# A change to a kernel

A Trainium2 kernel in raw Bass. Each change is traced through the code before it is run; then its result is given, and at the end why.

## The inputs

From the reference program:

~~~python
kernel_name = 'mk_conv_preact_d4_conv_nhwc128_r4_915453'
~~~

The reference program's inputs, by name, type and shape:

~~~text
x: float32 [16, 28, 28, 32]
L0_conv_w_qkv: float32 [32, 96]
L0_conv_b_qkv: float32 [96]
L0_conv_w_proj: float32 [32, 32]
L0_conv_b_proj: float32 [32]
L1_conv_w1: float32 [4, 8, 8]
L1_conv_dw: float32 [3, 3, 1, 32]
L1_conv_in_proj_w: float32 [64, 32]
L1_conv_conv1d_w: float32 [32, 3]
L1_conv_conv1d_b: float32 [32]
L1_conv_x_proj_w: float32 [24, 32]
L1_conv_dt_proj_w: float32 [32, 8]
L1_conv_dt_proj_b: float32 [32]
L1_conv_A_log: float32 [32, 8]
L1_conv_D_param: float32 [32]
L1_conv_out_proj_w: float32 [32, 32]
L1_conv_gamma: float32 [32]
L1_conv_beta: float32 [32]
L1_conv_w2: float32 [4, 8, 8]
L1_conv_wout: float32 [4, 8, 8]
L2_conv_Wa1: float32 [32, 16]
L2_conv_ba1: float32 [16]
L2_conv_Wa2: float32 [32, 16]
L2_conv_ba2: float32 [16]
L2_conv_Wb1: float32 [32, 16]
L2_conv_bb1: float32 [16]
L2_conv_Wb2: float32 [32, 16]
L2_conv_bb2: float32 [16]
L2_conv_ln2_g: float32 [16]
L2_conv_ln2_b: float32 [16]
L2_conv_Wg: float32 [32, 32]
L2_conv_bg: float32 [32]
L2_conv_Wz: float32 [16, 32]
L2_conv_bz: float32 [32]
L3_conv_Wix: float32 [32, 32]
L3_conv_Wim: float32 [32, 32]
L3_conv_Wfx: float32 [32, 32]
L3_conv_Wfm: float32 [32, 32]
L3_conv_Wcx: float32 [32, 32]
L3_conv_Wcm: float32 [32, 32]
L3_conv_Wox: float32 [32, 32]
L3_conv_Wom: float32 [32, 32]
L3_conv_bi: float32 [1, 32]
L3_conv_bf: float32 [1, 32]
L3_conv_bc: float32 [1, 32]
L3_conv_bo: float32 [1, 32]
~~~

## The kernel

This version passes the check below. Parts that the changes do not touch are left out, as marked.

~~~python
import numpy as np
import concourse.bass as bass
from concourse import mybir
from contextlib import ExitStack
F32 = mybir.dt.float32
BF16 = mybir.dt.bfloat16
ALU = mybir.AluOpType
ACT = mybir.ActivationFunctionType
AX = mybir.AxisListType
P = 128
B, H, W, C = 16, 28, 28, 32
G = P // C
J = B // G
T = H * W
N = J * T
SP = 7
LP = T // SP
WS = 7
WT = WS * WS
WP = 64
NH, HD = 4, 8
NW = W // WS
ST = WS * W
NS = N // ST
R, DS = 8, 8
C2 = 16
HT = T // 2
EPS = 1e-5
SCALE = HD ** -0.5
(U_Q, U_K, U_V, U_P, U_A, U_B, U_G, U_X, U_M) = (0, 1, 2, 3, 4, 5, 6, 7, 11)
(U_Z, U_X2, U_WO, U_OUT, U_U, U_CV, U_DL, NU) = (15, 16, 17, 18, 19, 22, 31, 32)
def build(nc, a, out):
    ctx = ExitStack()
    with ctx:
        def sb(name, shape, stack=ctx, dtype=F32):
            return stack.enter_context(nc.sbuf_tensor(name, shape, dtype))
        def sem(name):
            return ctx.enter_context(nc.semaphore(name))
        X = sb("X", [P, N])
        XN = sb("XN", [P, J * 30 * 30])
        BD = sb("BD", [P, NU, P])
        WBC = sb("WBC", [P, 2, 3 * C])
        sel = sb("sel", [3 * C, DS, P], ctx, BF16)
        ident = sb("ident", [P, P])
        bd = sb("bd", [P, G])
        m16 = sb("m16", [P, 16])
        mask8 = sb("mask8", [P, NH])
        m8 = sb("m8", [P, 8])
        maskz = sb("maskz", [P, G])
        WZ = sb("WZ", [P, 2, P])
        VB = sb("VB", [P, P])
        BL = sb("BL", [3, G, C])
        half3 = sb("half3", [3, 1])
        BAB = sb("BAB", [P, 2, C])
        epsc = sb("epsc", [P, 1])
        vec = sb("vec", [P, 16])
        (V_BQ, V_BK, V_BV, V_BP, V_CB, V_DTB, V_D, V_GA, V_BE, V_BG, V_BZ, V_LG, V_BQS, V_BZF, V_BO) = range(15)
        lnb = sb("lnb", [C2, 1])
        Aneg = sb("Aneg", [P, DS])
        W4 = sb("W4", [P, NU, C])
        wzraw = sb("wzraw", [P, C])
        wzs = sb("wzs", [P, C])
# ... lines 63 to 66 left out
        pairs = [ctx.enter_context(nc.psum_tensor(f"pair{i}", [P, 2, 512], F32)) for i in range(4)]
        banks = [pairs[i // 2][:, i % 2, :] for i in range(8)]
        TRB = 5
        setup = ExitStack()
        NB = sb("NB", [P, 18, C], setup)
        TB = sb("TB", [P, 18, C], setup)
        W8 = sb("W8", [P, 3, 8], setup)
        W8X = sb("W8X", [P, C], setup)
        DW = sb("DW", [P, 9], setup)
        C1 = sb("C1", [P, 3], setup)
        AL = sb("AL", [P, DS], setup)
        AE = sb("AE", [P, DS], setup)
        WIN = sb("WIN", [P, 1, C], setup)
# ... lines 80 to 82 left out
        XT = sb("XT", [P, J, G, SP, C], raw)
        XS = sb("XS", [P, J, SP, G, C], raw)
# ... lines 85 to 93 left out
        PT = sb("PT", [P, 2, 2, 2, P], att)
        AO = sb("AO", [P, 2, ST], att)
# ... lines 96 to 101 left out
        NA = 4
        S1 = sb("S1", [P, T + 2], ssm)
        DL = sb("DL", [P, 2, T], ssm)
# ... lines 105 to 108 left out
        NHC = 4
# ... lines 110 to 112 left out
        US = sb("US", [P, J, T], ssm)
        ZS = sb("ZS", [P, J, T], ssm)
        X2 = sb("X2", [P, J, T], ssm)
        YA = sb("YA", [P, 2, T], ssm)
        DU = sb("DU", [P, T], ssm)
# ... lines 118 to 126 left out
        XR = sb("XR", [P, 2, H, J, 32], tri)
# ... lines 128 to 133 left out
        ZT = sb("ZT", [P, 14 * P], tri)
        Gt = sb("Gt", [P, J, T], tri)
        Y = sb("Y", [P, J, T], tri)
# ... lines 137 to 139 left out
        gates = sb("gates", [P, 2, 5, 112], rec)
        hst = sb("hst", [P, 2, 112], rec)
        prods = sb("prods", [P, 2, 112], rec)
# ... lines 143 to 156 left out
        s_hf = sem("s_hf")
# ... lines 158 to 162 left out
        s_xn = sem("s_xn")
        def sems(names):
            return [sem(n) for n in names.split()]
        qk_d, v_r, s_r, t_r, av_r, pj_r, q_r, k_r, exp_r, ring_r = sems("qk_d v_r s_r t_r av_r pj_r q_r k_r exp_r ring_r")
        xw_r, km_r, pn_r, max_r, sub_r, sum_r, rec_r, ao_r, x1_r = sems("xw_r km_r pn_r max_r sub_r sum_r rec_r ao_r x1_r")
        PRODUCTS = "conv x2 u z delta xB xC out var wout".split()
        p_ = {n: sem("p_" + n) for n in PRODUCTS + ["B", "C"]}
        c_ = {n: sem("c_" + n) for n in PRODUCTS}
        a_e, a_u, a_l, a_w, a_da, a_rs = sems("a_e a_u a_l a_w a_da a_rs")
        v_b, v_s, v_c, v_cc, v_dl, v_du, v_y1, v_y2, v_nt1 = sems("v_b v_s v_c v_cc v_dl v_du v_y1 v_y2 v_nt1")
        g_ya, g_ml, g_cw, g_mid, g_low, g_nt0, g_nt2, s1z = sems("g_ya g_ml g_cw g_mid g_low g_nt0 g_nt2 s1z")
        t_pr, t_g, t_z, t_t, t_o, t_sg, t_gd, t_za, t_q, t_r1, t_r2 = sems("t_pr t_g t_z t_t t_o t_sg t_gd t_za t_q t_r1 t_r2")
        t_te, t_xr, t_p1, t_zc, t_c, t_v, t_n, t_y, t_x3, t_pp, t_zz = sems("t_te t_xr t_p1 t_zc t_c t_v t_n t_y t_x3 t_pp t_zz")
        r_z, r_zo, r_t, r_x, r_g, r_go, r_th = sems("r_z r_zo r_t r_x r_g r_go r_th")
        r_in, r_1, r_c, r_h, r_te, r_o = sems("r_in r_1 r_c r_h r_te r_o")
        s_out = [sem("s_out0"), sem("s_out1")]
        block = ctx.enter_context(nc.Block())
        def strip(s):
            return bass.ds(s * ST, ST)
        def windows(ap):
            return ap.rearrange("p (r w c) -> p w r c", r=WS, w=NW)
        def bcast(ap, axis, n):
            ap = ap.unsqueeze(axis)
            shape = list(ap.shape)
            shape[axis] = n
            return ap.broadcast_to(shape)
        def flat(buf):
            return buf[:, :, :].rearrange("p b t -> p (b t)")
        def evac_in(eng, q):
            n, stop = 4 * q, 4 * q + 4
            while n < stop:
                j, s = divmod(n, SP)
                m = min(stop - n, SP - s)
                src = banks[q][:, LP * (n % 4):LP * (n % 4 + m)].rearrange("p (s t) -> p s t", s=m)
                dst = X[:, T * j:T * j + T].rearrange("p (t s) -> p s t", s=SP)[:, s:s + m]
                ins = (eng.activation(dst, src, ACT.Copy) if eng is nc.scalar else eng.tensor_copy(dst, src))
                n += m
            ins.then_inc(s_ev, 1)
        def halves(ap):
            return ap.rearrange("p (h t) -> p h t", h=2)
        PAIR = dict(B=0, C=1, conv=2, u=2, delta=2, xC=2, xB=3, wout=3, out=3, var=3, z=3, x2=3)
        def result(name):
            return pairs[PAIR[name]][:, :, 0:HT]
        FACTORS = (0, 1, 4, 5)
        LAST = (6, 7, 2, 3)
        def take_z(eng, g, columns):
            first = 4 - 4 * (g % 2)
            for b in columns:
                dst = Zc[32 * b:32 * b + H, :, C2 * g:C2 * g + C2].rearrange("p j c -> p c j")
                src = banks[first + b][32 * b:32 * b + H, 0:448].rearrange("p (c j) -> p c j", c=C2)
                ins = eng.activation(dst, src, ACT.Copy) if eng is nc.scalar else eng.tensor_copy(dst, src)
            return ins
        def parts(i):
            return [b if 0 <= b < J else None for b in (i + 2, i + 1, i, i - 1, i - 2)]
        def upper(ap):
            return ap.bitcast(BF16).rearrange("p (t two) -> p t two", two=2)[:, :, 1]
        SSM_STEPS = range(-2, J + 2)
        def rep(dram, off, rows, cols, stride):
            return bass.AP(dram.tensor, off, [[0, G], [stride, rows], [1, cols]])
        loads = {}
        def load(eng, dst, src, stage=1):
            s = s_wp if eng is nc.gpsimd else s_w[stage]
            eng.dma_start(dst, src).then_inc(s, 16)
            loads[s.name] = loads.get(s.name, 0) + 1
        def col(eng, k, name, off=0, stage=1):
            load(eng, vec[:, k:k + 1], bass.AP(a[name].tensor, off, [[0, G], [1, C], [1, 1]]), stage)
        def loaded(eng, stage):
            for s in (s_w[stage], s_wp)[0:2 - min(stage, 1)]:
                eng.wait_ge(s, 16 * loads[s.name])
        @block.sync
        def _(eng):
# ... lines 234 to 257 left out
            def w4(u, name, cols=C, stride=C, c0=0):
                load(eng, W4[:, u, c0:c0 + cols], rep(a[name], 0, C, cols, stride), 2)
# ... lines 260 to 263 left out
            for k, m in enumerate("oifc"):
                w4(U_X + k, f"L3_conv_W{m}x")
                w4(U_M + k, f"L3_conv_W{m}m")
            load(eng, wzraw[:, :], bass.AP(a["L2_conv_Wz"].tensor, 0, [[0, 8], [C, C2], [1, C]]), 2)
            with nc.allow_non_contiguous_dma(reason="small per-channel vectors"):
                col(eng, V_BG, "L2_conv_bg", stage=2)
                col(eng, V_BO, "L3_conv_bo", stage=2)
                load(eng, vec[:, V_LG:V_LG + 1], bass.AP(a["L2_conv_ln2_g"].tensor, 0, [[0, 8], [1, C2], [1, 1]]), 2)
            for k, m in enumerate(("ba1", "ba2", "bb1", "bb2")):
                load(eng, BAB[:, k // 2, C2 * (k % 2):C2 * (k % 2) + C2], bass.AP(a["L2_conv_" + m].tensor, 0, [[0, P], [1, C2]]), 2)
            for k, m in enumerate("ifc"):
                load(eng, BL[k:k + 1, :, :], bass.AP(a["L3_conv_b" + m].tensor, 0, [[0, 1], [0, G], [1, C]]), 2)
            ov = out.rearrange("b h w c -> (b h w c)").rearrange("(r p c) -> p r c", p=112, c=C)
            def store(t, par):
                eng.wait_ge(r_o, t + 1)
                eng.dma_start(ov[:, bass.ds(t * 4, 4), :], Os[:, par]).then_inc(s_out[par], 16)
            with eng.Fori(0, H // 2) as it:
                store(it * 2, 0)
                store(it * 2 + 1, 1)
            for p_ in range(2):
                eng.wait_ge(s_out[p_], 16 * (H // 2))
        @block.gpsimd
        def _(eng):
            eng.memset(NB[:, 16:18, :], 0.0).then_inc(s_z0, 1)
            eng.memset(ident[:, :], 0.0).then_inc(s_mk, 1)
            for m in (bd, m16, m8):
                eng.memset(m[:, :], 1.0).then_inc(s_mk, 1)
            eng.wait_ge(s_mk, 4)
            eng.affine_select(out=ident[:, :], in_=ident[:, :], compare_op=ALU.not_equal, fill=1.0,
                              base=0, pattern=[[-1, P]], channel_multiplier=1).then_inc(s_mk, 1)
            for m, w, n in ((bd, 32, G), (m16, 8, 16), (m8, 16, 8)):
                eng.affine_select(out=m[:, :], in_=m[:, :], compare_op=ALU.is_ge, fill=0.0,
                                  base=0, pattern=[[-w, n]], channel_multiplier=1).then_inc(s_mk, 1)
            eng.memset(half3[:, :], 0.5).then_inc(s_hf, 1)
            eng.wait_ge(s_hf, 1)
            eng.affine_select(out=half3[:, :], in_=half3[:, :], compare_op=ALU.not_equal, fill=1.0,
                              base=-2, pattern=[[0, 1]], channel_multiplier=1).then_inc(s_hf, 1)
            eng.wait_ge(s_mk, 8)
            for m, w, n in ((bd, 32, G), (m16, 8, 16), (m8, 16, 8)):
                eng.affine_select(out=m[:, :], in_=m[:, :], compare_op=ALU.is_ge, fill=0.0,
                                  base=w - 1, pattern=[[w, n]], channel_multiplier=-1).then_inc(s_mk, 1)
            with nc.allow_non_contiguous_dma(reason="small per-channel vectors"):
                for k in range(3):
                    col(eng, V_BQ + k, "L0_conv_b_qkv", C * k, stage=0)
                col(eng, V_BP, "L0_conv_b_proj", stage=0)
            eng.wait_ge(s_ev, 8)
# ... lines 310 to 312 left out
            def pool_att(s, par):
# ... lines 314 to 330 left out
                if cur:
                    for g in range(G):
                        eng.wait_ge(rec_r, 4 * s + g + 1)
                        pg = Pr[:, par, g, :, 0:WT]
                        eng.tensor_tensor(pg, pg, bcast(rc[:, g, :], 2, WT), ALU.mult).then_inc(pn_r, 1)
            for s in (-1, 0, 1, 2):
                pool_att(s, s % 2)
# ... lines 338 to 345 left out
            def pool_ssm(i):
                f, k, c, m, w = parts(i)
                def add(n):
                    if c is None:
                        return
                    eng.wait_ge(v_c, DS * c + n + 1)
                    if n > 1:
                        eng.wait_ge(g_ya, (DS - 1) * c + n - 1)
                    y = YA[:, c % 2, :]
                    eng.tensor_tensor(y, y, hC[:, n % NHC, :], ALU.add).then_inc(g_ya, 1)
                def split(s, name):
                    if k is None:
                        return
                    eng.wait_ge(c_[name], k + 1)
                    two, one = BCf[0:2 * C, k % 2, s, :], BCf[0:C, k % 2, s, :]
                    eng.tensor_tensor(two, two, upper(two), ALU.subtract).then_inc(g_mid, 1)
                    eng.wait_ge(g_mid, 2 * k + s + 1)
                    eng.tensor_tensor(one, one, upper(one), ALU.subtract).then_inc(g_low, 1)
                if w is not None and w < J - 1:
                    eng.wait_ge(v_nt1, w + 1)
# ... lines 366 to 404 left out
        def _(eng):
            chain = [0]
            def link(ins):
                chain[0] += 1
                ins.then_inc(s_a, 1)
                eng.wait_ge(s_a, chain[0])
# ... lines 411 to 416 left out
            def gn(layer):
                eng.wait_ge(s_mv, layer + 1)
                if layer:
                    eng.wait_ge(s_xn, J * layer)
                link(eng.activation(lnv[:, :], mv[:, :, 1], ACT.Ln, bias=epsc[:, 0:1]))
                eng.activation(rstd[:, :], lnv[:, :], ACT.Exp, scale=-0.5).then_inc(s_rs, 1)
            gn(0)
            loaded(eng, 0)
            eng.wait_ge(s_mk2, 2)
            def act_att(s, par):
# ... lines 427 to 431 left out
                if nxt:
# ... lines 433 to 435 left out
                    eng.activation(Qw[:, np_, :, 0:WT].rearrange("p w (r c) -> p w r c", r=WS),
                                   windows(banks[4][:, 0:ST]), ACT.Identity,
                                   bias=vec[:, V_BQS:V_BQS + 1], scale=SCALE).then_inc(q_r, 1)
                    if not fixed or s >= 1:
                        eng.wait_ge(km_r, s)
                    eng.activation(Ks[:, np_].rearrange("p w (r c) -> p w r c", r=WS),
                                   windows(banks[4][:, ST:2 * ST]), ACT.Identity,
                                   bias=vec[:, V_BK:V_BK + 1]).then_inc(k_r, 1)
                for g in range(G):
                    if prv:
# ... lines 446 to 480 left out
            def act_ssm(i):
                f, k, c, m, w = parts(i)
                q = None if k is None else k % 2
                def decays(*states):
                    if c is None:
                        return
                    for n in states:
                        if DS * c + n >= NA:
                            eng.wait_ge(v_s, DS * c + n - NA + 1)
                        eng.activation(dA[:, n % NA, :], DL[:, c % 2, :], ACT.Exp, scale=Aneg[:, n:n + 1]).then_inc(a_da, 1)
                if c is not None:
                    eng.wait_ge(v_dl, c + 1)
                decays(0, 1)
                if k is not None:
# ... lines 495 to 497 left out
                    eng.activation(halves(sp[:, SP_E, :]), result("delta"), ACT.Abs, bias=vec[:, V_DTB:V_DTB + 1])
                    eng.activation(halves(sp[:, SP_M, :]), result("delta"), ACT.Relu, bias=vec[:, V_DTB:V_DTB + 1]).then_inc(c_["delta"], 1)
                    for s, name in enumerate(("xB", "xC")):
                        eng.wait_ge(p_[name], k + 1)
# ... lines 502 to 504 left out
                if k is not None:
                    eng.wait_ge(c_["delta"], k + 1)
                    eng.activation(sp[:, SP_E, :], sp[:, SP_E, :], ACT.Exp, scale=-1.0).then_inc(a_e, 1)
                decays(2, 3)
                if k is not None:
                    eng.wait_ge(a_e, k + 1)
                    eng.activation(sp[:, SP_U, :], sp[:, SP_E, :], ACT.Identity, bias=1.0).then_inc(a_u, 1)
                if m is not None:
                    eng.wait_ge(p_["out"], m + 1)
# ... lines 514 to 522 left out
                if m is not None:
                    eng.wait_ge(p_["var"], m + 1)
                    eng.activation(halves(lv[:, :]), result("var"), ACT.Ln, bias=epsc[:, 0:1]).then_inc(c_["var"], 1)
                if k is not None:
                    eng.wait_ge(a_l, k + 1)
                    eng.activation(sp[:, SP_W, :], sp[:, SP_L, :], ACT.Exp, scale=-1.0).then_inc(a_w, 1)
                if m is not None:
                    eng.wait_ge(c_["var"], m + 1)
                    eng.activation(rs[:, :], lv[:, :], ACT.Exp, scale=-0.5).then_inc(a_rs, 1)
                decays(6, 7)
                if f is not None:
# ... lines 534 to 539 left out
                    eng.wait_ge(p_["u"], f + 1)
                    eng.activation(halves(US[:, f, :]), result("u"), ACT.Silu, bias=vec[:, V_CB:V_CB + 1]).then_inc(c_["u"], 1)
                    eng.wait_ge(p_["z"], f + 1)
                    eng.activation(halves(ZS[:, f, :]), result("z"), ACT.Silu).then_inc(c_["z"], 1)
# ... lines 544 to 550 left out
            for n in range(14):
# ... lines 552 to 555 left out
                if 3 <= n < 11:
                    m = n - 3
                    eng.wait_ge(t_g, m + 1)
                    eng.activation(flat(Gt)[:, m * HT:(m + 1) * HT], banks[2 + m % 2][:, 0:HT], ACT.Sigmoid,
                                   bias=vec[:, V_BG:V_BG + 1]).then_inc(t_gd, 1)
            for g in range(G):
                eng.wait_ge(t_z, g + 1)
# ... lines 563 to 568 left out
            eng.wait_ge(t_v, G)
            eng.activation(zst[:, 2], zst[:, 1], ACT.Ln, bias=epsc[:, 0:1], scale=1.0 / C2).then_inc(t_r1, 1)
            eng.wait_ge(t_r1, 1)
            eng.activation(zst[:, 3], zst[:, 2], ACT.Exp, scale=-0.5).then_inc(t_r2, 1)
            for n in range(4):
                eng.wait_ge(t_t, n + 1)
                m = min(4, 14 - 4 * n) * P
                eng.activation(ZT[:, 512 * n:512 * n + m], banks[4 + n % 2][:, 0:m], ACT.Copy).then_inc(t_te, 1)
            gn(3)
            def act_step(t, par):
                eng.wait_ge(r_z, t + 1)
                if not isinstance(t, int) or t >= 2:
                    eng.wait_ge(r_h, t - 1)
                eng.activation(gates[:, par, 1:4].rearrange("p k n -> p (k n)"), banks[par][:, 0:336], ACT.Tanh).then_inc(r_g, 1)
                eng.wait_ge(r_zo, t + 1)
                eng.activation(gates[:, par, 0, :], banks[6 + par][:, 0:112], ACT.Tanh, bias=vec[:, V_BO:V_BO + 1]).then_inc(r_go, 1)
                eng.wait_ge(r_c, t + 1)
                eng.activation(tcn[:, :], gates[:, 1 - par, 4, :], ACT.Tanh, scale=0.5).then_inc(r_th, 1)
            act_step(0, 0)
            act_step(1, 1)
            with eng.Fori(1, H // 2) as it:
                act_step(it * 2, 0)
                act_step(it * 2 + 1, 1)
        @block.tensor
        def _(eng):
            eng.wait_ge(s_mk, 11)
# ... lines 595 to 603 left out
            def pe_att(s, par):
# ... lines 605 to 628 left out
                if nxt:
# ... lines 630 to 635 left out
                    eng.matmul(banks[4][:, 0:ST], BD[:, U_Q, :], XN[:, strip(s + 1)], start=True, stop=True)
                    eng.matmul(banks[4][:, ST:2 * ST], BD[:, U_K, :], XN[:, strip(s + 1)], start=True, stop=True).then_inc(qk_d, 1)
                def project():
                    eng.wait_ge(ao_r, s - 1)
                    if nxt:
                        eng.wait_ge(k_r, s + 2)
                    elif s > NS:
                        eng.wait_ge(x1_r, NS - 1)
                    eng.matmul(banks[4][:, 0:ST], BD[:, U_P, :], AO[:, par, :], start=True, stop=True).then_inc(pj_r, 1)
                last = fixed and s == NS
                base = 6 * (s - 1) + 4 - (2 if last else 0)
                def transposes(g):
                    eng.wait_ge(pn_r, 4 * (s - 1) + g + 1)
                    if g == 0:
                        eng.wait_ge(ring_r, base if last else base - 2)
                    elif g == 1:
                        eng.wait_ge(ring_r, base)
                    else:
                        eng.wait_ge(ring_r, base + g - 1)
                    bk = banks[5 + (par + 1 + g) % 2]
                    for k in range(4):
# ... lines 657 to 659 left out
                def av(g):
                    eng.wait_ge(ring_r, base + g + 1)
                    if g == 0 and (not fixed or s >= 2):
                        eng.wait_ge(ao_r, s - 1)
                    for w in range(NW):
                        for e in range(2):
                            ins = eng.matmul(banks[7][C * g:C * g + C, WT * w:WT * w + WT], Vst[:, np_, w, g, e, :],
                                             PT[:, g % 2, w // 2, e, 64 * (w % 2):64 * (w % 2) + WT],
                                             start=(e == 0), stop=(e == 1))
                    ins.then_inc(av_r, 1)
# ... lines 670 to 688 left out
                if nxt:
                    eng.wait_ge(xw_r, s + 2)
                    if prv:
                        eng.wait_ge(ring_r, base + 3)
                    for w in range(NW):
                        ins = eng.matmul(banks[5 + (par + 1) % 2][:, P * w:P * w + P], xw[:, np_, w].rearrange("p u k -> p (u k)"),
# ... lines 695 to 707 left out
            def claim(name):
                last = [n for n in order if PAIR[n] == PAIR[name]]
                if last:
                    eng.wait_ge(c_[last[-1]], order.count(last[-1]))
                order.append(name)
            def product(name, w, rhs):
                claim(name)
                for h in range(2):
                    ins = eng.matmul(result(name)[0:w.shape[-1], h, :], w, rhs[:, HT * h:HT * h + HT], start=True, stop=True)
                ins.then_inc(p_[name], 1)
# ... lines 718 to 720 left out
                def spread(name, n):
                    if c is None or n < 0:
                        return
                    s = "BC".index(name)
                    eng.wait_ge(g_low, 2 * c + s + 1)
                    eng.wait_ge((v_b, v_c)[s], DS * c + n)
                    for h in range(2):
                        ins = eng.matmul(result(name)[:, h, :], sel[:, n, :], upper(BCf[:, c % 2, s, HT * h:HT * h + HT]),
                                         start=True, stop=True)
                    ins.then_inc(p_[name], 1)
# ... lines 731 to 743 left out
                def inner(first, last):
                    if f is None:
                        return
                    if first == 0:
                        eng.wait_ge(c_["conv"], f + 1)
                        claim("u")
                    for n in range(first, last):
                        h, tap = divmod(n, 3)
                        ins = eng.matmul(result("u")[:, h, :], BD[:, U_U + tap, :], S1[:, HT * h + tap:HT * h + tap + HT],
                                         start=(tap == 0), stop=(tap == 2))
                    if last == 6:
                        ins.then_inc(p_["u"], 1)
                def slot(n):
                    spread("B", n)
                    spread("C", n - 1)
# ... lines 759 to 803 left out
            for n in range(14):
# ... lines 805 to 815 left out
                if 3 <= n < 11:
# ... lines 817 to 819 left out
                    eng.matmul(banks[2 + m % 2][:, 0:HT].rearrange("p (y x) -> p y x", x=W), BD[:, U_G, :],
                               XR[:, 0, 14 * (m % 2):14 * (m % 2) + 14, m // 2, 0:W], start=True, stop=True).then_inc(t_g, 1)
            eng.wait_ge(t_sg, 14)
            for g in range(G):
# ... lines 824 to 844 left out
            for n in range(8):
                q, par = n % 4, n // 4
                m = min(4, 14 - 4 * q) * P
                eng.wait_ge(t_te, q + 1)
                if n >= 4:
                    eng.wait_ge(t_y, n - 3)
                eng.matmul(banks[LAST[n % 4]][:, 0:m], WZ[:, par, :], ZT[:, 512 * q:512 * q + m],
                           start=True, stop=True).then_inc(t_o, 1)
            def residual(q):
                if q >= 2:
                    eng.wait_ge(r_te, q - 1)
                for k in range(4):
                    ins = eng.transpose(banks[2 + q % 2][0:112, P * k:P * k + P], X[:, 112 * (4 * q + k):112 * (4 * q + k) + 112], ident[:, :])
                ins.then_inc(r_x, 1)
            def biases(t, par):
                if not isinstance(t, int) or t >= 2:
                    eng.wait_ge(r_g, t - 1)
                eng.matmul(banks[par][:, 0:336].rearrange("p (k n) -> p k n", k=3), BL[:, :, :].rearrange("k g c -> k (g c)"),
                           bcast(ident[0:3, 0:3], 2, 112), start=True, stop=False, skip_group_check=True)
            def inputs(t, par):
                if not isinstance(t, int) or t >= 2:
                    biases(t, par)
                zb = banks[par]
                xt = XN[:, 0:N].rearrange("p (b t) -> p b t", b=J)[:, :, bass.ds(t * W, W)]
                if not isinstance(t, int) or t >= 2:
                    eng.wait_ge(r_go, t - 1)
                for k in range(1, 4):
                    eng.matmul(zb[:, 112 * k - 112:112 * k].rearrange("p (b n) -> p b n", b=J), BD[:, U_X + k, :], xt,
                               start=False, stop=False, skip_group_check=True)
                eng.matmul(banks[6 + par][:, 0:112].rearrange("p (b n) -> p b n", b=J), BD[:, U_X, :], xt,
                           start=True, stop=False, skip_group_check=True)
            def recur(t, par):
                zb = banks[par]
                if not isinstance(t, int) or t >= 1:
                    eng.wait_ge(r_h, t)
                else:
                    eng.wait_ge(r_in, 1)
                for k in range(1, 4):
                    ins = eng.matmul(zb[:, 112 * k - 112:112 * k], BD[:, U_M + k, :], hst[:, 1 - par, :], start=False, stop=True,
                                     skip_group_check=True)
                ins.then_inc(r_z, 1)
                eng.matmul(banks[6 + par][:, 0:112], BD[:, U_M, :], hst[:, 1 - par, :], start=False, stop=True,
                           skip_group_check=True).then_inc(r_zo, 1)
            def turn(t, par):
                eng.wait_ge(r_h, t + 1)
                if not isinstance(t, int) or t >= 2:
                    eng.wait_ge(r_o, t - 1)
                eng.transpose(banks[4 + par][0:112, 0:P], hst[:, par, :], ident[:, :]).then_inc(r_t, 1)
            biases(0, 0)
            biases(1, 1)
            eng.wait_ge(s_xn, 4 * J)
            inputs(0, 0)
            recur(0, 0)
            residual(0)
            inputs(1, 1)
            for t in range(1, 7):
                recur(t, t % 2)
                residual(t)
                turn(t - 1, 1 - t % 2)
                inputs(t + 1, 1 - t % 2)
            with eng.Fori(3, H // 2 - 1) as it:
                recur(it * 2 + 1, 1)
                turn(it * 2, 0)
                inputs(it * 2 + 2, 0)
                recur(it * 2 + 2, 0)
                turn(it * 2 + 1, 1)
                inputs(it * 2 + 3, 1)
            recur(H - 1, 1)
            turn(H - 2, 0)
            turn(H - 1, 1)
        @block.vector
        def _(eng):
            chain = [0]
            def link(ins):
                chain[0] += 1
                ins.then_inc(s_v, 1)
                eng.wait_ge(s_v, chain[0])
# ... lines 922 to 928 left out
            def column_stats(j):
                for h in range(2):
                    ins = eng.bn_stats(stats[:, j, h, :], X[:, T * j + HT * h:T * j + HT * h + HT])
                return ins
            def gn_stats(layer, first=0):
                if layer:
                    eng.wait_ge(s_xn, J * layer)
                for j in range(first, J):
                    ins = column_stats(j)
                link(ins)
                for j in range(J):
                    ins = eng.bn_aggr(mv[:, j, :], stats[:, j].rearrange("p h s -> p (h s)"))
                ins.then_inc(s_mv, 1)
                eng.wait_ge(s_mv, layer + 1)
            def gn_apply(layer, dst):
                eng.wait_ge(s_rs, layer + 1)
                for j in range(J):
                    src = X[:, T * j:T * j + T]
                    d = dst(j)
                    if len(d.shape) == 3:
                        src = src.rearrange("p (y x) -> p y x", y=H)
                    eng.tensor_scalar(d, src, mv[:, j, 0:1], rstd[:, j:j + 1], ALU.subtract, ALU.mult).then_inc(s_xn, 1)
            eng.wait_ge(s_ev, 8)
            gn_stats(0)
            eng.wait_ge(s_mk, 11)
            loaded(eng, 0)
            def spread_weights(u0, u1):
                return eng.tensor_tensor(BD[:, u0:u1, :].rearrange("p u (g c) -> p u g c", g=G), bcast(W4[:, u0:u1, :], 2, G),
                                         bcast(bcast(bd[:, :], 1, u1 - u0), 3, C), ALU.mult)
            eng.tensor_scalar(vec[:, V_BQS:V_BQS + 1], vec[:, V_BQ:V_BQ + 1], SCALE, None, ALU.mult)
            eng.tensor_reduce(mask8[:, :], m16[:, :].rearrange("p (g h) -> p h g", g=G), AX.X, ALU.add)
            spread_weights(U_Q, U_P + 1)
            gn_apply(0, lambda j: XN[:, T * j:T * j + T])
            loaded(eng, 1)
            eng.wait_ge(s_hf, 2)
            link(eng.tensor_tensor(maskz[:, :], m8[:, 0:4], m8[:, 4:8], ALU.add))
            for k, dst in ((0, W8X[:, :]), (1, NB[:, 1, :]), (2, NB[:, 2, :])):
                ins = eng.tensor_tensor(dst.rearrange("p (h i) -> p h i", h=4), bcast(W8[:, k, :], 1, 4), bcast(mask8[:, :], 2, 8), ALU.mult)
            link(ins)
            for k in range(3):
                eng.tensor_scalar(NB[:, 4 + k, :], WIN[:, 0, :], C1[:, k:k + 1], None, ALU.mult)
            for k in range(9):
                ins = eng.tensor_scalar(NB[:, 7 + k, :], W8X[:, :], DW[:, k:k + 1], None, ALU.mult)
            link(ins)
            link(eng.transpose(TB[:, :, :].rearrange("p u c -> p (u c)"), NB[:, :, :].rearrange("p u c -> p (u c)")))
            assert chain[0] == TRB
            link(eng.tensor_reduce(omean[:, :], TB[:, 3, :], AX.X, ALU.add))
            link(eng.tensor_scalar(omean[:, :], omean[:, :], 1.0 / C, None, ALU.mult))
            link(eng.tensor_scalar(TB[:, 3, :], TB[:, 3, :], omean[:, 0:1], None, ALU.subtract))
# ... lines 978 to 994 left out
            def dve_att(s, par):
# ... lines 996 to 1000 left out
                if cur:
                    for part in range(2):
# ... lines 1003 to 1007 left out
                        for g in groups:
# ... lines 1009 to 1011 left out
                            eng.tensor_tensor(Ts[:, g, :, :], banks[g][:, 0:392].rearrange("p (m k) -> p m k", k=WT),
                                              bcast(mx[:, g, :], 2, WT), ALU.subtract).then_inc(sub_r, 1)
                if prv2:
                    eng.wait_ge(pj_r, s - 1)
                    xs = X[:, strip(s - 2)]
                    eng.scalar_tensor_tensor(xs, banks[4][:, 0:ST], vec[:, V_BP:V_BP + 1], xs, ALU.add, ALU.add).then_inc(x1_r, 1)
                if cur:
                    for g in range(G):
# ... lines 1020 to 1026 left out
                if prv:
                    eng.wait_ge(av_r, 4 * s)
                    eng.tensor_scalar(windows(AO[:, np_, :]), banks[7][:, 0:ST].rearrange("p (w r c) -> p w r c", w=NW, r=WS),
                                      vec[:, V_BV:V_BV + 1], None, ALU.add).then_inc(ao_r, 1)
            for s in (0, 1, 2):
                dve_att(s, s % 2)
# ... lines 1033 to 1038 left out
                    for j in ((0, 1), (2,))[s - 15]:
                        eng.wait_ge(x1_r, NS // J * (j + 1))
                        column_stats(j)
            eng.wait_ge(x1_r, NS)
            gn_stats(1, first=J - 1)
            eng.wait_ge(s_bd, 1)
            img = XN[:, :].rearrange("p (b y x) -> p b y x", b=J, y=30)
            gn_apply(1, lambda j: img[:, j, 1:29, 1:29])
            loaded(eng, 2)
            eng.tensor_scalar(W4[:, U_X:U_X + 3, :], W4[:, U_X:U_X + 3, :], 0.5, None, ALU.mult)
            eng.tensor_scalar(W4[:, U_M:U_M + 3, :], W4[:, U_M:U_M + 3, :], 0.25, None, ALU.mult)
            eng.tensor_scalar(W4[:, U_M + 3, :], W4[:, U_M + 3, :], 0.5, None, ALU.mult)
            eng.tensor_scalar(vec[:, V_BO:V_BO + 1], vec[:, V_BO:V_BO + 1], 0.5, None, ALU.mult)
            link(eng.tensor_scalar(BL[:, :, :], BL[:, :, :], half3[:, 0:1], None, ALU.mult))
            spread_weights(U_A, U_Z)
            eng.memset(WZ[:, :, :], 0.0)
            link(eng.tensor_scalar(wzs[:, :], wzraw[:, :], vec[:, V_LG:V_LG + 1], None, ALU.mult))
            for par in range(2):
                rows = slice(64 * par, 64 * par + 64)
                eng.tensor_tensor(WZ[rows, par].rearrange("p (g c) -> p g c", g=G), bcast(wzs[rows], 1, G), bcast(maskz[rows], 2, C), ALU.mult)
            def dve_ssm(i):
                f, k, c, m, w = parts(i)
                def times_b(n):
                    eng.wait_ge(p_["B"], DS * c + n + 1)
                    eng.wait_ge(v_du, c + 1)
                    if DS * c + n >= 2:
                        eng.wait_ge(v_s, DS * c + n - 1)
                    eng.tensor_tensor(halves(dBu[:, n % 2, :]), halves(DU[:, :]), result("B"), ALU.mult).then_inc(v_b, 1)
                def scan(n):
                    eng.wait_ge(v_b, DS * c + n + 1)
                    eng.wait_ge(a_da, DS * c + n + 1)
                    if DS * c + n >= 2:
                        eng.wait_ge(v_c, DS * c + n - 1)
                    eng.tensor_tensor_scan(Hs[:, n % 2, :], dA[:, n % NA, :], dBu[:, n % 2, :], 0.0, ALU.mult, ALU.add).then_inc(v_s, 1)
                def times_c(n):
                    eng.wait_ge(p_["C"], DS * c + n + 1)
                    eng.wait_ge(v_s, DS * c + n + 1)
                    if n == 0:
                        dst = YA[:, c % 2, :]
                    else:
                        dst = hC[:, n % NHC, :]
                        before = (DS - 1) * c + n - NHC if n > NHC else (DS - 1) * c + min(n - NHC, 0)
                        if before > 0:
                            eng.wait_ge(g_ya, before)
                    eng.tensor_tensor(halves(dst), halves(Hs[:, n % 2, :]), result("C"), ALU.mult).then_inc(v_c, 1)
                def slot(n):
                    if c is not None:
                        times_b(n)
                        if n:
                            times_c(n - 1)
                        scan(n)
# ... lines 1090 to 1108 left out
                if m is not None:
                    eng.wait_ge(g_ya, (DS - 1) * (m + 1))
                    if m:
                        eng.wait_ge(v_y2, m)
                    eng.scalar_tensor_tensor(y1[:, :], US[:, m, :], vec[:, V_D:V_D + 1], YA[:, m % 2, :], ALU.mult, ALU.add).then_inc(v_y1, 1)
                    eng.wait_ge(v_y1, m + 1)
                    if m:
# ... lines 1116 to 1120 left out
                if k is not None:
                    eng.wait_ge(a_u, k + 1)
                    eng.scalar_tensor_tensor(sp[:, SP_C, :], sp[:, SP_U, :], 1.0, sp[:, SP_E, :], ALU.subtract, ALU.subtract).then_inc(v_cc, 1)
                if w is not None:
                    eng.wait_ge(p_["wout"], w + 1)
# ... lines 1126 to 1131 left out
                if k is not None:
                    eng.wait_ge(g_ml, k + 1)
                    eng.wait_ge(g_cw, k + 1)
                    if k >= 2:
                        eng.wait_ge(a_da, DS * (k - 1))
                    eng.tensor_tensor(DL[:, k % 2, :], sp[:, SP_M, :], sp[:, SP_C, :], ALU.subtract).then_inc(v_dl, 1)
                if k is not None:
                    eng.wait_ge(v_dl, k + 1)
# ... lines 1140 to 1150 left out
            for n in range(14):
# ... lines 1152 to 1154 left out
                eng.tensor_tensor(p1[:, n % 4].rearrange("p (m c) -> p m c", m=16), banks[FACTORS[n % 4]][:, :].rearrange("p (m c) -> p m c", m=16),
                                  bcast(BAB[:, n // 7, :], 1, 16), ALU.add).then_inc(t_p1, 1)
            for s in range(G + 1):
                if s < G:
# ... lines 1159 to 1164 left out
                    link(eng.tensor_reduce(zst[:, 0, g, :], zg, AX.X, ALU.add))
                    eng.scalar_tensor_tensor(zg, bcast(zst[:, 0, g, :], 2, C2), -1.0 / C2, zg, ALU.mult, ALU.add).then_inc(t_c, 1)
                if s:
                    g = s - 1
# ... lines 1169 to 1172 left out
            for q in range(4):
                cols = slice(8 * q, min(8 * q + 8, H))
                zq = Zc[:, cols, :].rearrange("p j (g c) -> p j g c", g=G)
                eng.tensor_tensor(zq, zq, bcast(zst[:, 3, :, cols].rearrange("p g j -> p j g"), 3, C2), ALU.mult).then_inc(t_n, 1)
            eng.wait_ge(t_gd, 8)
            for n in range(8):
# ... lines 1179 to 1184 left out
                Yj, Gj = [m[:, :, :, js].rearrange("p b i j -> p j b i") for m in (Yv, Gv)]
                eng.scalar_tensor_tensor(Yj, src, vec[:, V_BZF:V_BZF + 1], Gj, ALU.add, ALU.mult).then_inc(t_y, 1)
            eng.memset(hst[:, :, :], 0.0)
            eng.memset(gates[:, 0, 4, :], 0.0).then_inc(r_in, 1)
            eng.wait_ge(t_y, 8)
            for j in range(J):
                xs = X[:, T * j:T * j + T]
# ... lines 1192 to 1197 left out
            gn_apply(3, lambda j: XN[:, T * j:T * j + T])
            eng.wait_ge(r_in, 1)
            Rv = Rt[:, :, :].rearrange("p (g m) c -> p m g c", g=G)
            def output(t, par):
                eng.wait_ge(r_t, t + 1)
                if isinstance(t, int) and t < 7:
                    eng.wait_ge(r_te, t + 1)
                if not isinstance(t, int) or t >= 2:
                    eng.wait_ge(s_out[par], (t - par) * 8)
                eng.scalar_tensor_tensor(Os[:, par].rearrange("p g c -> p (g c)"), banks[4 + par][0:112, 0:P], 0.5,
                                         Rt[:, bass.ds(t * 4, 4), :].rearrange("p g c -> p (g c)"), ALU.mult, ALU.add).then_inc(r_o, 1)
            def dve_step(t, par):
                eng.wait_ge(r_g, t + 1)
                eng.scalar_tensor_tensor(prods[:, :, :], gates[:, par, 1:3, :], 1.0, gates[:, par, 3:5, :],
                                         ALU.add, ALU.mult).then_inc(r_1, 1)
                eng.wait_ge(r_1, t + 1)
                eng.scalar_tensor_tensor(gates[:, 1 - par, 4, :], prods[:, 1, :], 0.5, prods[:, 0, :],
                                         ALU.mult, ALU.add).then_inc(r_c, 1)
                if not isinstance(t, int) or t >= 1:
                    output(t - 1, 1 - par)
                eng.wait_ge(r_go, t + 1)
                eng.wait_ge(r_th, t + 1)
                eng.scalar_tensor_tensor(hst[:, par, :], gates[:, par, 0, :], 1.0, tcn[:, :], ALU.add, ALU.mult).then_inc(r_h, 1)
            for t in range(8):
                dve_step(t, t % 2)
                if t < 7:
                    eng.wait_ge(r_x, t + 1)
                    eng.tensor_copy(Rv[:, 4 * t:4 * t + 4], banks[2 + t % 2][0:112, :].rearrange("p (m g c) -> p m g c", m=4, g=G)).then_inc(r_te, 1)
            with eng.Fori(4, H // 2) as it:
                dve_step(it * 2, 0)
                dve_step(it * 2 + 1, 1)
            output(H - 1, 1)
_INS = ['x', 'L0_conv_w_qkv', 'L0_conv_b_qkv', 'L0_conv_w_proj', 'L0_conv_b_proj', 'L1_conv_w1', 'L1_conv_dw',
        'L1_conv_in_proj_w', 'L1_conv_conv1d_w', 'L1_conv_conv1d_b', 'L1_conv_x_proj_w', 'L1_conv_dt_proj_w',
        'L1_conv_dt_proj_b', 'L1_conv_A_log', 'L1_conv_D_param', 'L1_conv_out_proj_w', 'L1_conv_gamma', 'L1_conv_beta',
        'L1_conv_w2', 'L1_conv_wout', 'L2_conv_Wa1', 'L2_conv_ba1', 'L2_conv_Wa2', 'L2_conv_ba2', 'L2_conv_Wb1',
        'L2_conv_bb1', 'L2_conv_Wb2', 'L2_conv_bb2', 'L2_conv_ln2_g', 'L2_conv_ln2_b', 'L2_conv_Wg', 'L2_conv_bg',
        'L2_conv_Wz', 'L2_conv_bz', 'L3_conv_Wix', 'L3_conv_Wim', 'L3_conv_Wfx', 'L3_conv_Wfm', 'L3_conv_Wcx',
        'L3_conv_Wcm', 'L3_conv_Wox', 'L3_conv_Wom', 'L3_conv_bi', 'L3_conv_bf', 'L3_conv_bc', 'L3_conv_bo']
def kernel(**inputs):
# ... lines 1238 to 1241 left out
    for name in _INS:
        v = np.ascontiguousarray(inputs[name])
        arrays[f"in_{name}"] = v
        aps[name] = nc.dram_tensor(f"in_{name}", v.shape, mybir.dt.from_np(v.dtype), kind="ExternalInput").ap()
    out = nc.dram_tensor("out", (B, H, W, C), F32, kind="ExternalOutput").ap()
# ... lines 1247 to 1250 left out
~~~

## The check

Each version is built for the chip and then run in the instruction-level simulator with its race detector on. The run must end, and the outputs must be finite and agree with the reference within bounds. A version can fail by a data race, a semaphore race, a deadlock, NaN or inf, wrong values, a read of memory that it has not written, or a refusal by the build. The simulator fills memory that was never written with NaN and refuses most reads of bytes that still belong to an earlier tile.

## Change 1, to the kernel above

~~~diff
--- before.py
+++ after.py
@@ -49,8 +49,8 @@
         maskz = sb("maskz", [P, G])
         WZ = sb("WZ", [P, 2, P])
         VB = sb("VB", [P, P])
-        BL = sb("BL", [3, G, C])
-        half3 = sb("half3", [3, 1])
+        BL = sb("BL", [3 * C, G, C])
+        pick = sb("pick", [3 * C, 3, 112], ctx, BF16)
         BAB = sb("BAB", [P, 2, C])
         epsc = sb("epsc", [P, 1])
         vec = sb("vec", [P, 16])
@@ -173,8 +173,8 @@
         g_ya, g_ml, g_cw, g_mid, g_low, g_nt0, g_nt2, s1z = sems("g_ya g_ml g_cw g_mid g_low g_nt0 g_nt2 s1z")
         t_pr, t_g, t_z, t_t, t_o, t_sg, t_gd, t_za, t_q, t_r1, t_r2 = sems("t_pr t_g t_z t_t t_o t_sg t_gd t_za t_q t_r1 t_r2")
         t_te, t_xr, t_p1, t_zc, t_c, t_v, t_n, t_y, t_x3, t_pp, t_zz = sems("t_te t_xr t_p1 t_zc t_c t_v t_n t_y t_x3 t_pp t_zz")
-        r_z, r_zo, r_t, r_x, r_g, r_go, r_th = sems("r_z r_zo r_t r_x r_g r_go r_th")
-        r_in, r_1, r_c, r_h, r_te, r_o = sems("r_in r_1 r_c r_h r_te r_o")
+        r_z, r_zc, r_zo, r_t, r_x, r_g, r_gc, r_go, r_th = sems("r_z r_zc r_zo r_t r_x r_g r_gc r_go r_th")
+        r_in, r_1, r_2, r_c, r_h, r_te, r_o = sems("r_in r_1 r_2 r_c r_h r_te r_o")
         s_out = [sem("s_out0"), sem("s_out1")]
         block = ctx.enter_context(nc.Block())
         def strip(s):
@@ -271,8 +271,11 @@
                 load(eng, vec[:, V_LG:V_LG + 1], bass.AP(a["L2_conv_ln2_g"].tensor, 0, [[0, 8], [1, C2], [1, 1]]), 2)
             for k, m in enumerate(("ba1", "ba2", "bb1", "bb2")):
                 load(eng, BAB[:, k // 2, C2 * (k % 2):C2 * (k % 2) + C2], bass.AP(a["L2_conv_" + m].tensor, 0, [[0, P], [1, C2]]), 2)
+            eng.wait_ge(s_hf, 1)
             for k, m in enumerate("ifc"):
-                load(eng, BL[k:k + 1, :, :], bass.AP(a["L3_conv_b" + m].tensor, 0, [[0, 1], [0, G], [1, C]]), 2)
+                for piece in range(3):
+                    row = C * piece + k
+                    load(eng, BL[row:row + 1, :, :], bass.AP(a["L3_conv_b" + m].tensor, 0, [[0, 1], [0, G], [1, C]]), 2)
             ov = out.rearrange("b h w c -> (b h w c)").rearrange("(r p c) -> p r c", p=112, c=C)
             def store(t, par):
                 eng.wait_ge(r_o, t + 1)
@@ -294,10 +297,7 @@
             for m, w, n in ((bd, 32, G), (m16, 8, 16), (m8, 16, 8)):
                 eng.affine_select(out=m[:, :], in_=m[:, :], compare_op=ALU.is_ge, fill=0.0,
                                   base=0, pattern=[[-w, n]], channel_multiplier=1).then_inc(s_mk, 1)
-            eng.memset(half3[:, :], 0.5).then_inc(s_hf, 1)
-            eng.wait_ge(s_hf, 1)
-            eng.affine_select(out=half3[:, :], in_=half3[:, :], compare_op=ALU.not_equal, fill=1.0,
-                              base=-2, pattern=[[0, 1]], channel_multiplier=1).then_inc(s_hf, 1)
+            eng.memset(BL[:, :, :], 0.0).then_inc(s_hf, 1)
             eng.wait_ge(s_mk, 8)
             for m, w, n in ((bd, 32, G), (m16, 8, 16), (m8, 16, 8)):
                 eng.affine_select(out=m[:, :], in_=m[:, :], compare_op=ALU.is_ge, fill=0.0,
@@ -579,9 +579,11 @@
                 eng.wait_ge(r_z, t + 1)
                 if not isinstance(t, int) or t >= 2:
                     eng.wait_ge(r_h, t - 1)
-                eng.activation(gates[:, par, 1:4].rearrange("p k n -> p (k n)"), banks[par][:, 0:336], ACT.Tanh).then_inc(r_g, 1)
+                eng.activation(gates[:, par, 1:3].rearrange("p k n -> p (k n)"), banks[par][:, 0:224], ACT.Tanh, scale=0.5).then_inc(r_g, 1)
+                eng.wait_ge(r_zc, t + 1)
+                eng.activation(gates[:, par, 3, :], banks[2 + par][:, 0:112], ACT.Tanh).then_inc(r_gc, 1)
                 eng.wait_ge(r_zo, t + 1)
-                eng.activation(gates[:, par, 0, :], banks[6 + par][:, 0:112], ACT.Tanh, bias=vec[:, V_BO:V_BO + 1]).then_inc(r_go, 1)
+                eng.activation(gates[:, par, 0, :], banks[6 + par][:, 0:112], ACT.Tanh, bias=vec[:, V_BO:V_BO + 1], scale=0.5).then_inc(r_go, 1)
                 eng.wait_ge(r_c, t + 1)
                 eng.activation(tcn[:, :], gates[:, 1 - par, 4, :], ACT.Tanh, scale=0.5).then_inc(r_th, 1)
             act_step(0, 0)
@@ -852,44 +854,52 @@
                            start=True, stop=True).then_inc(t_o, 1)
             def residual(q):
                 if q >= 2:
-                    eng.wait_ge(r_te, q - 1)
+                    eng.wait_ge(r_o, q - 1)
                 for k in range(4):
-                    ins = eng.transpose(banks[2 + q % 2][0:112, P * k:P * k + P], X[:, 112 * (4 * q + k):112 * (4 * q + k) + 112], ident[:, :])
+                    ins = eng.transpose(banks[4 + q % 2][0:112, P * k:P * k + P], X[:, 112 * (4 * q + k):112 * (4 * q + k) + 112], ident[:, :])
                 ins.then_inc(r_x, 1)
             def biases(t, par):
                 if not isinstance(t, int) or t >= 2:
                     eng.wait_ge(r_g, t - 1)
-                eng.matmul(banks[par][:, 0:336].rearrange("p (k n) -> p k n", k=3), BL[:, :, :].rearrange("k g c -> k (g c)"),
-                           bcast(ident[0:3, 0:3], 2, 112), start=True, stop=False, skip_group_check=True)
+                pieces = upper(BL[:, :, :].rearrange("k g c -> k (g c)"))
+                eng.matmul(banks[par][:, 0:224], pieces, pick[:, 0:2].rearrange("k q n -> k (q n)"),
+                           start=True, stop=False, skip_group_check=True)
+                if not isinstance(t, int) or t >= 2:
+                    eng.wait_ge(r_gc, t - 1)
+                eng.matmul(banks[2 + par][:, 0:112], pieces, pick[:, 2], start=True, stop=False, skip_group_check=True)
             def inputs(t, par):
                 if not isinstance(t, int) or t >= 2:
                     biases(t, par)
-                zb = banks[par]
+                zb = (None, banks[par][:, 0:112], banks[par][:, 112:224], banks[2 + par][:, 0:112])
                 xt = XN[:, 0:N].rearrange("p (b t) -> p b t", b=J)[:, :, bass.ds(t * W, W)]
                 if not isinstance(t, int) or t >= 2:
                     eng.wait_ge(r_go, t - 1)
                 for k in range(1, 4):
-                    eng.matmul(zb[:, 112 * k - 112:112 * k].rearrange("p (b n) -> p b n", b=J), BD[:, U_X + k, :], xt,
+                    eng.matmul(zb[k].rearrange("p (b n) -> p b n", b=J), BD[:, U_X + k, :], xt,
                                start=False, stop=False, skip_group_check=True)
                 eng.matmul(banks[6 + par][:, 0:112].rearrange("p (b n) -> p b n", b=J), BD[:, U_X, :], xt,
                            start=True, stop=False, skip_group_check=True)
             def recur(t, par):
-                zb = banks[par]
+                zb = (None, banks[par][:, 0:112], banks[par][:, 112:224], banks[2 + par][:, 0:112])
                 if not isinstance(t, int) or t >= 1:
                     eng.wait_ge(r_h, t)
                 else:
                     eng.wait_ge(r_in, 1)
-                for k in range(1, 4):
-                    ins = eng.matmul(zb[:, 112 * k - 112:112 * k], BD[:, U_M + k, :], hst[:, 1 - par, :], start=False, stop=True,
-                                     skip_group_check=True)
-                ins.then_inc(r_z, 1)
+                for k in (2, 1, 3):
+                    ins = eng.matmul(zb[k], BD[:, U_M + k, :], hst[:, 1 - par, :], start=False, stop=True, skip_group_check=True)
+                    if k == 1:
+                        ins.then_inc(r_z, 1)
+                ins.then_inc(r_zc, 1)
                 eng.matmul(banks[6 + par][:, 0:112], BD[:, U_M, :], hst[:, 1 - par, :], start=False, stop=True,
                            skip_group_check=True).then_inc(r_zo, 1)
             def turn(t, par):
                 eng.wait_ge(r_h, t + 1)
                 if not isinstance(t, int) or t >= 2:
                     eng.wait_ge(r_o, t - 1)
+                if isinstance(t, int) and t < 7:
+                    eng.wait_ge(r_te, t + 1)
                 eng.transpose(banks[4 + par][0:112, 0:P], hst[:, par, :], ident[:, :]).then_inc(r_t, 1)
+            eng.wait_ge(t_y, 8)
             biases(0, 0)
             biases(1, 1)
             eng.wait_ge(s_xn, 4 * J)
@@ -960,7 +970,6 @@
             spread_weights(U_Q, U_P + 1)
             gn_apply(0, lambda j: XN[:, T * j:T * j + T])
             loaded(eng, 1)
-            eng.wait_ge(s_hf, 2)
             link(eng.tensor_tensor(maskz[:, :], m8[:, 0:4], m8[:, 4:8], ALU.add))
             for k, dst in ((0, W8X[:, :]), (1, NB[:, 1, :]), (2, NB[:, 2, :])):
                 ins = eng.tensor_tensor(dst.rearrange("p (h i) -> p h i", h=4), bcast(W8[:, k, :], 1, 4), bcast(mask8[:, :], 2, 8), ALU.mult)
@@ -1045,11 +1054,14 @@
             img = XN[:, :].rearrange("p (b y x) -> p b y x", b=J, y=30)
             gn_apply(1, lambda j: img[:, j, 1:29, 1:29])
             loaded(eng, 2)
-            eng.tensor_scalar(W4[:, U_X:U_X + 3, :], W4[:, U_X:U_X + 3, :], 0.5, None, ALU.mult)
-            eng.tensor_scalar(W4[:, U_M:U_M + 3, :], W4[:, U_M:U_M + 3, :], 0.25, None, ALU.mult)
-            eng.tensor_scalar(W4[:, U_M + 3, :], W4[:, U_M + 3, :], 0.5, None, ALU.mult)
             eng.tensor_scalar(vec[:, V_BO:V_BO + 1], vec[:, V_BO:V_BO + 1], 0.5, None, ALU.mult)
-            link(eng.tensor_scalar(BL[:, :, :], BL[:, :, :], half3[:, 0:1], None, ALU.mult))
+            link(eng.tensor_scalar(W4[:, U_M:U_M + 4, :], W4[:, U_M:U_M + 4, :], 0.5, None, ALU.mult))
+            bl = BL[:, :, :].rearrange("p g c -> p (g c)")
+            link(eng.tensor_tensor(bl[0:2 * C], bl[0:2 * C], upper(bl[0:2 * C]), ALU.subtract))
+            link(eng.tensor_tensor(bl[0:C], bl[0:C], upper(bl[0:C]), ALU.subtract))
+            for q in range(3):
+                rows = slice(C * q, C * q + C)
+                eng.tensor_copy(pick[rows], bcast(ident[rows, C * q:C * q + 3], 2, 112))
             spread_weights(U_A, U_Z)
             eng.memset(WZ[:, :, :], 0.0)
             link(eng.tensor_scalar(wzs[:, :], wzraw[:, :], vec[:, V_LG:V_LG + 1], None, ALU.mult))
@@ -1208,9 +1220,13 @@
                                          Rt[:, bass.ds(t * 4, 4), :].rearrange("p g c -> p (g c)"), ALU.mult, ALU.add).then_inc(r_o, 1)
             def dve_step(t, par):
                 eng.wait_ge(r_g, t + 1)
-                eng.scalar_tensor_tensor(prods[:, :, :], gates[:, par, 1:3, :], 1.0, gates[:, par, 3:5, :],
+                eng.scalar_tensor_tensor(prods[:, 1, :], gates[:, par, 2, :], 1.0, gates[:, par, 4, :],
                                          ALU.add, ALU.mult).then_inc(r_1, 1)
+                eng.wait_ge(r_gc, t + 1)
+                eng.scalar_tensor_tensor(prods[:, 0, :], gates[:, par, 1, :], 1.0, gates[:, par, 3, :],
+                                         ALU.add, ALU.mult).then_inc(r_2, 1)
                 eng.wait_ge(r_1, t + 1)
+                eng.wait_ge(r_2, t + 1)
                 eng.scalar_tensor_tensor(gates[:, 1 - par, 4, :], prods[:, 1, :], 0.5, prods[:, 0, :],
                                          ALU.mult, ALU.add).then_inc(r_c, 1)
                 if not isinstance(t, int) or t >= 1:
@@ -1222,7 +1238,7 @@
                 dve_step(t, t % 2)
                 if t < 7:
                     eng.wait_ge(r_x, t + 1)
-                    eng.tensor_copy(Rv[:, 4 * t:4 * t + 4], banks[2 + t % 2][0:112, :].rearrange("p (m g c) -> p m g c", m=4, g=G)).then_inc(r_te, 1)
+                    eng.tensor_copy(Rv[:, 4 * t:4 * t + 4], banks[4 + t % 2][0:112, :].rearrange("p (m g c) -> p m g c", m=4, g=G)).then_inc(r_te, 1)
             with eng.Fori(4, H // 2) as it:
                 dve_step(it * 2, 0)
                 dve_step(it * 2 + 1, 1)
~~~

### Trace

1. The diff, in order.
- `BL` grows from [3, G, C] to [96, G, C]; `half3` goes; `pick` [96, 3, 112] bf16 is new.
- Semaphores `r_zc`, `r_gc`, `r_2` are new.
- Sync waits `s_hf` 1, then loads nine rows of `BL` (0-2, 32-34, 64-66).
- GpSimd: a memset of `BL` replaces the `half3` memset and select.
- `act_step`: i,f from `banks[par]` 0:224 with scale 0.5; c from `banks[2 + par]`; o with scale 0.5.
- `residual` moves from banks 2/3 to 4/5, and its wait from `r_te` to `r_o`.
- `biases`, `inputs`, `recur`: c moves to bank 2+par; bf16 pieces.
- `turn`: new `r_te` wait for int t < 7. The PE waits `t_y` 8 before `biases`.
- Vector: the `s_hf` 2 wait goes; weight scaling changes; `BL` split and `pick` copies are added.
- `dve_step`: `prods` in two instructions. The residual copy reads bank 4+t%2.

2. `BL` fill. GpSimd does `eng.memset(BL[:, :, :], 0.0).then_inc(s_hf, 1)` after only its `s_mk` 4 wait, which its own five earlier instructions satisfy in part (one ident memset and three others give 4). Sync waits `s_hf` 1, then issues nine loads on `s_w[2]`. `load` counts them, and Vector's `loaded(eng, 2)` waits for 16 times the count. Memset, DMA and Vector read are therefore chained, zero rows included. No remaining line reads `half3`, so its wait can go.

3. Does the split give the bias? Rows 0:64 become x - hi(x) = r1 in the first linked subtract; rows 0:32 become r1 - hi(r1) in the second. `upper` then gives third, second and first pieces in row groups 0, 32, 64. Both SBUF inputs start at partition 0, so the quadrants agree. `pick[rows]` is [32, 3, 112], and `bcast(ident[rows, C*q:C*q+3], 2, 112)` has that shape: a one where row 32q+k meets block k. K=96, M=128, N=224 or 112, both operands bf16, output fp32 in one bank. The sum over the three groups is the bias. Correct.

4. Scales. `"oifc"` puts o at U_X, i at +1, f at +2, c at +3. `hst` holds 2h, so `W4[:, U_M:U_M + 4]` times 0.5 gives the plain preactivation for all four. ACTIVATE computes func(scale*in + bias), so i,f become tanh(z/2), c tanh(z), and o tanh(z/2 + b/2) with V_BO halved. The former factors (0.5, 0.25, and 0.5/0.5/1 on the bias) match these. The `W4` scaling is linked before `spread_weights(U_A, U_Z)` reads it.

5. Are `pick` and `BL` ready for the PE? Their Vector writes precede the `t_y` increments in that strict FIFO, with linked instructions between, and the PE now waits `t_y` 8. The same wait frees banks 2 and 3, last written by the `LAST` matmuls and read by the `t_y` instructions. All eight `t_o` matmuls are issued before it, with waits of at most `t_y` 4, so no cycle arises. Banks 4 and 5 were read by ACT under `t_te`, which the PE awaited through 4.

6. Gate banks. `recur` issues k = 2, 1, 3: `r_z` rides on k=1, after both writes to `banks[par]`; `r_zc` rides on k=3 in the other bank. The Trainium skill's PSUM page states that a matmul starts and completes in program order, so `r_z` covers k=2. While ACT reads `banks[par]`, k=3 writes bank 2+par, a different bank. `biases(t)` waits `r_g` t-1 and `r_gc` t-1: for t=2 both are 1, the reads of step 0. For t=8 both are 7, step 6. Start=True then clears only a bank whose old contents have been read. Closed.

7. `prods`. The f product waits `r_g` t+1, the c product `r_gc` t+1, and the combination waits `r_1` and `r_2` at t+1. `gates[:, par, 4]` came from step t-1, and `r_g` t+1 follows `r_z` t+1, which follows `r_h` t. Each semaphore has one incrementer per step. Closed.

8. Banks 4/5, first trips. `residual(0)` fills bank 4, `r_x` 1. Vector finishes step 0, copies bank 4, `r_te` 1. `residual(1)` fills bank 5. `turn(0,0)` waits `r_h` 1 and `r_te` 1, then overwrites bank 4 columns 0:128. `output(0)` reads it within Vector step 1 and gives `r_o` 1. `residual(2)` waits `r_o` 1. `turn(1,1)` waits `r_te` 2. Vector's copy 1 needs only `r_x` 2, already issued. No cycle.

9. Middle and last static trip. t=3: `residual(3)` waits `r_o` 2, then `turn(2,0)` waits `r_te` 3. t=6: `recur(6,0)`; `residual(6)` waits `r_o` 5 and fills bank 4, columns 0:512; `turn(5,1)` waits `r_te` 6 on bank 5; `inputs(7,1)`. Copy 6 of bank 4 is still to come, since Vector copies for every `t < 7`.

10. First dynamic trip, it=3: `recur(it * 2 + 1, 1)` waits `r_h` 7; then `turn(it * 2, 0)` is turn 6 on bank 4. Is copy 6 ordered before it? The new wait sits under `if isinstance(t, int) and t < 7:`, and here t is a loop expression, as the neighbouring `not isinstance(t, int)` guards assume. No `r_te` wait is emitted. What remains is `r_h` 7 and `r_o` t-1 = 5.

11. Does either imply the copy? Vector runs `dve_step(6, 0)`, whose last instruction gives `r_h` 7, and only afterwards waits `r_x` 7 and issues the `tensor_copy` from `banks[4][0:112, :]` with `r_te` 7. `r_o` 5 is output(4), from step 5, earlier still. `recur(7)` waits only on `r_h` 7. Between `r_h` 7 and the transpose stand four matmuls of `recur(7)`, with no wait on anything after copy 6. So the transpose writes bank 4, partitions 0:112, columns 0:128, unordered with a Vector read of those bytes. It is also a same-bank, same-quadrant pairing of TensorE write and VectorE read, which the Trainium skill's PSUM page calls a collision.

12. Remaining points. Later turns 7 and up touch banks with no residual left to copy; `turn(7,1)` waits `r_h` 8, after copies 5 and 6 in Vector order. `pick` adds 672 bytes per partition; the full total cannot be formed. Left-out lines of other stages do not lie between `r_h` 7 and turn 6: both sequences are printed whole.

13. Weighing. Arithmetic, shapes, the gate semaphores and the static trips hold. The one fault is certain in the ordering graph: the guard for `r_te` reaches turns 0 to 5 but not turn 6, though residual 6 exists. Nothing earlier hangs or gives wrong values. The forecast is a race report on bank 4 between turn 6 and copy 6.

Verdict before the run: it fails with a data race (chance of passing: 4 in 100).

### Result

The version failed with a data race.

~~~text
PsumBankConflict: PSUM bank conflict (core 0): PE WRITE(pair2) and the earlier DVE READ(pair2) both use PSUM bank 4, partitions 0-31, and nothing orders them: the earlier instruction is DVE instruction #624 and engine PE is only synchronized with DVE instructions through #623.
Prior Instruction I-4071 : DVE TensorCopy wait:S[r_x]>=7 out=[dt.float32@Rt_set+768:[[3584, 112], [32, 4], [896, 4], [1, 32]]] in=[dt.float32@pair2_set:[[1024, 112], [1, 512]]]  update:S[r_te]++1
Current Instruction I-2857 :  PE Matmult wait:S[r_o]>=R[PE_tmp_2854] out=[dt.float32@pair2_set:[[1024, 112], [1, 128]]] in=[dt.float32@ident_set:[[128, 128], [1, 128]], dt.float32@hst_set:[[224, 128], [1, 112]]] start_tensor_calc=True stop_tensor_calc=True is_transpose=True tile_size=(128, 128) tile_position=(0, 0)  update:S[r_t]++1
~~~

## Trying a fix

Steps 10 and 11 found it. The message's PE Matmult waiting on `r_o` is turn 6, which writes `pair2` bank 4; the TensorCopy waiting `r_x` 7, DVE instruction #624, is copy 6. PE is synchronized only through #623. The repair can supply `r_te` 7 before that transpose.

~~~diff
--- before.py
+++ after.py
@@ -897,6 +897,5 @@
                 if not isinstance(t, int) or t >= 2:
                     eng.wait_ge(r_o, t - 1)
-                if isinstance(t, int) and t < 7:
-                    eng.wait_ge(r_te, t + 1)
+                eng.wait_ge(r_te, t + 1 if isinstance(t, int) and t < 7 else 7)
                 eng.transpose(banks[4 + par][0:112, 0:P], hst[:, par, :], ident[:, :]).then_inc(r_t, 1)
             eng.wait_ge(t_y, 8)
~~~

Turns 0 to 5 keep their counts; every later turn waits for `r_te` 7, so turn 6 follows copy 6. Copy 6 needs only `r_x` 7 and Vector's step 6, whose `output(5)` needs turn 5, all issued before the loop, so no cycle forms. The count stops at seven, so later waits stay satisfied. A fault hidden behind this report remains possible in the new bias pieces or semaphores, but the printed orders hold. Chance of passing: 91 in 100.

The patched version passed the check.

The run confirms that copy 6 is now ordered before turn 6 and that no second fault shows in this check; the patched version was not run on a chip. The patch cures the fault. It gives up the overlap of copy 6 with turn 6, which was the fault, and with the matmuls of `inputs(8)`, which the PE issues after turn 6. From turn 7 on, `r_h` already covers all copies, so the wait adds no order there. One `r_te` 7 wait before the `Fori` line would also do.

## Why change 1 failed

The rule that decides the case is that two engines need a semaphore between their accesses to one PSUM bank and quadrant; it rests on the Trainium skill's PSUM page. Before the change the residuals had banks 2 and 3 to themselves, apart from the banks of `turn`, so no such wait was needed. By that page an overlap on a chip raises `PSUM_COLLISION` and can spoil the data read; the overlap is possible, not run.

The trace in hindsight. The forecast was right, and steps 10 and 11 decided it. Recounts hold: four matmuls in `recur(7)`, 672 bytes for `pick`, `r_o` 5 from output(4), `t_y` 4 as the highest earlier wait in the eight `t_o` matmuls. The patched version, which differs by the one wait in `turn`, passed. That settles the doubts closed in steps 3 to 7 about bias pieces, scales, gate banks and `prods`, and the unformed space total of step 12, for this check only.

To carry over. When a change makes two uses share a PSUM bank and guards the new wait by `isinstance(t, int)`, list the producer's last index and check that the consumer with that index is in the static part; if it is in a dynamic trip, look for a wait that gives the order, before the loop or among those that the dynamic trips issue too.
